# A change to a kernel

A Trainium2 kernel in raw Bass. Each change is traced through the code before it is run; then its result is given, and at the end why.

## The inputs

From the reference program:

~~~python
kernel_name = 'mk_perceiver_d2_seqx_r8_5f9300'
~~~

The reference program's inputs, by name, type and shape:

~~~text
x: float32 [2, 128, 256]
ctx_2048: float32 [2, 2048, 256]
L0_xattn_Wq: float32 [256, 256]
L0_xattn_Wk: float32 [256, 256]
L0_xattn_Wv: float32 [256, 256]
L0_attn_w_q: float32 [256, 2048]
L0_attn_b_q: float32 [2048]
L0_attn_w_k: float32 [256, 2048]
L0_attn_b_k: float32 [2048]
L0_attn_w_v: float32 [256, 2048]
L0_attn_b_v: float32 [2048]
L0_attn_w_o: float32 [2048, 256]
L0_attn_b_o: float32 [256]
L0_ffn_w1: float32 [682, 256]
L0_ffn_w3: float32 [682, 256]
L0_ffn_w2: float32 [256, 682]
L1_xattn_decay: float32 []
L1_xattn_W_in: float32 [256, 256]
L1_xattn_b_in: float32 [256]
L1_xattn_W_out: float32 [256, 256]
L1_xattn_b_out: float32 [256]
L1_xattn_gamma: float32 [256]
L1_xattn_beta: float32 [256]
L1_attn_W_mem: float32 [256, 288]
L1_attn_conv_k: float32 [4, 1, 288]
L1_attn_W_q: float32 [256, 512]
L1_attn_theta: float32 [1, 1, 32, 8, 8]
L1_attn_decay_slopes: float32 [28]
L1_attn_anchor_slopes: float32 [4]
L1_attn_score_scale: float32 [32]
L1_attn_W_re: float32 [32, 8, 48]
L1_attn_W_im: float32 [32, 8, 48]
L1_attn_norm_scale: float32 [1, 1, 32, 8]
L1_attn_W_out: float32 [768, 256]
L1_ffn_gate_w: float32 [16, 256]
L1_ffn_expert_gate_up: float32 [16, 352, 256]
L1_ffn_expert_down: float32 [16, 256, 176]
L1_ffn_shared_gate_up: float32 [1408, 256]
L1_ffn_shared_down: float32 [256, 704]
L1_ffn_shared_gate_vec: float32 [1, 256]
~~~

## The kernel

This version passes the check below. Parts that the changes do not touch are left out, as marked.

~~~python
from contextlib import ExitStack
import math
import concourse.bass as bass
from concourse import mybir
F32 = mybir.dt.float32
F16 = mybir.dt.float16
F32R = mybir.dt.float32r
U32 = mybir.dt.uint32
ALU = mybir.AluOpType
ACT = mybir.ActivationFunctionType
AX_X = mybir.AxisListType.X
P = 128
B, L, D = 2, 128, 256
KT = D // P
M = 2048
MB = M // P
NB = B * MB
XH, XD = 32, 8
GROUPS = XH // 4
SUBS = 4
ACC_BANKS = (7, 5)
CTX_SLOTS = V_SLOTS = P_SLOTS = 4
VP = 34
AH, AD = 16, 128
HID, HT_FFN = 682, 6
FCHUNK = HT_FFN * D // 4
CK, CH, CM = 32, 8, 8
NF = CK * CH * CM
FT = NF // P
CONV = 4
SW = 48
E, TOPK, EI = 16, 4, 176
SHARED = 4
UNITS = E + SHARED
ORDER = tuple(range(E, UNITS)) + tuple(range(E))
DT = 28
TWO_PI = 2.0 * math.pi
ARENA = 9792
ROUND_MAGIC = 1.5 * 2.0 ** 23
def build_program(nc, io):
    ctx = ExitStack()
    with ctx:
        sems = {}
        def sem(name):
            if name not in sems:
                sems[name] = ctx.enter_context(nc.semaphore(name))
            return sems[name]
        def sb(name, shape, dt=F32):
            return ctx.enter_context(nc.sbuf_tensor("sb_" + name, shape, dt))
        ps = ctx.enter_context(nc.psum_tensor("ps", [P, 8, 512], F32))
# ... lines 51 to 98 left out
        def cut(start, n):
            return arena[:, start:start + n]
        halves = sb("halves", [P, 4096], F32R)
        wkv_half = halves[:, 0:2048].rearrange("p (c k n) -> p c k n", c=2, k=KT)
        ctx_half = halves[:, 2048:3072].rearrange("p (s c k m) -> p s c k m", s=2, c=2, k=KT)
        HALF_PRODUCTS = ((0, 0), (1, 0), (0, 1))
        o = 0
        ctxT = cut(o, 4 * 256).rearrange("p (s k m) -> p s k m", s=4, k=KT); o += 1024
        kraw = cut(o, 512).rearrange("p (s n) -> p s n", s=2); o += 512
        kms = cut(o, 64).rearrange("p (s n) -> p s n", s=2); o += 64
# ... lines 109 to 156 left out
        LN_OF = {"xattn": 0, "attn": 1, "ffn": 2, "summary": 3, "summary2": 4, "phase": 5, "moe": 6}
        WARM = {0: 20, 1: 24, 2: 24, 5: 75, 6: 24}
        @block.sync
        def _(sp):
            sp.dma_start(x[:], io["x"].rearrange("b l d -> l b d")).then_inc(sem("x_loaded"), 16)
            sp.dma_start(id32[:], io["id32"]).then_inc(sem("x_loaded"), 16)
            sp.dma_start(ctxT[:, 0], io["ctx"][0]).then_inc(sem("ctx_loaded0"), 16)
            sp.dma_start(w_xq, io["w_xq"]).then_inc(sem("wq_loaded"), 16)
            sp.dma_start(decay[:], io["decay"]).then_inc(sem("decay_loaded"), 16)
            sp.dma_start(ctxT[:, 1], io["ctx"][1]).then_inc(sem("ctx_loaded1"), 16)
            sp.dma_start(id16[:], io["id16"]).then_inc(sem("id16_loaded"), 16)
            for s in range(2, CTX_SLOTS):
                sp.dma_start(ctxT[:, s], io["ctx"][s]).then_inc(sem(f"ctx_loaded{s}"), 16)
            rest = list(loads)
            for m in range(CTX_SLOTS, NB):
                sp.wait_ge(sem("ctx_weighted"), m - CTX_SLOTS + 1)
                sp.dma_start(ctxT[:, m % CTX_SLOTS], io["ctx"][m]).then_inc(sem(f"ctx_loaded{m % CTX_SLOTS}"), 16)
                if rest:
                    name, dst, src = rest.pop(0)
                    sp.dma_start(dst, src).then_inc(sem(name), 16)
            sp.wait_ge(sem("ctx_weighted"), NB)
            sp.wait_ge(sem("geo_summed"), 4)
            sp.dma_start(w_q4[:], io["w_q4"]).then_inc(sem("late_loaded"), 16)
            sp.wait_ge(sem("scores_done"), 2 * NB)
            sp.dma_start(w_ri[:], io["w_ri"]).then_inc(sem("w_ri_loaded"), 16)
            sp.dma_start(w_out2, io["w_out2"]).then_inc(sem("late_loaded"), 16)
# ... lines 183 to 225 left out
        Y_BANKS = (0, 7, 1)
# ... lines 227 to 229 left out
        H = cut(0, B * UNITS * EI).rearrange("p (b n) -> p b n", b=B)
        HT = cut(7040, 4 * 512).rearrange("p (s t b n) -> p s t b n", s=4, t=2, b=B)
# ... lines 232 to 243 left out
        def layer_norm(dve, k, add=None, src=x, normed=True, apart=False):
            def normalise(b):
                dve.wait_ge(sem("ln_rstd"), B * k + b + 1)
                nc.vector.tensor_scalar(xn[:, b], src[:, b], mv[:, b, 0:1], rstd[:, b:b + 1], ALU.subtract,
                                        ALU.mult).then_inc(sem("ln_normed"), 1)
# ... lines 249 to 255 left out
            if not normed:
                dve.wait_ge(sem("ln_stats"), B * (k + 1))
            for b in range(B if normed and not apart else 0):
                normalise(b)
        def ln_copy(dve, n, bank):
            dve.wait_ge(sem("ln_transposed"), n + 1)
            nc.vector.tensor_copy(xnT[:, :, :, 3:], ps[:, bank].rearrange("p (k b l) -> p k b l", k=KT, b=B)
                                  ).then_inc(sem("xnT_ready"), 1)
        def split_x(dve, half, bank, name):
            t = ps[:, bank].rearrange("p (k n) -> p k n", k=KT)
            high = half[:, 0] if half.dtype == F16 else half[:, 0].bitcast(F32)
            nc.vector.tensor_copy(half[:, 0], t).then_inc(sem(name + "_high"), 1)
            dve.wait_ge(sem(name + "_high"), 1)
            nc.vector.tensor_tensor(half[:, 1], t, high, ALU.subtract).then_inc(sem(name + "_low"), 1)
        def ln_rstd(act, k, batch=None):
            for b in range(B) if batch is None else (batch,):
                act.wait_ge(sem("ln_stats"), B * k + b + 1)
                nc.scalar.activation(lnv[:, b:b + 1], mv[:, b, 1:2], ACT.Ln, bias=1e-5).then_inc(sem("ln_log"), 1)
                act.wait_ge(sem("ln_log"), B * k + b + 1)
                nc.scalar.activation(rstd[:, b:b + 1], lnv[:, b:b + 1], ACT.Exp, scale=-0.5).then_inc(sem("ln_rstd"), 1)
        def keep_warm(n, bank):
            o = ones[:].bitcast(F16)
            for _ in range(n):
                nc.tensor.matmul(ps[:, bank, 0:256], o[:, 0:P], o, start=True, stop=True)
        def ln_transpose(pe, k, bank):
            if k == LN_OF["attn"]:
                pe.wait_ge(sem("heads_taken"), 1)
                keep_warm(WARM[k], 7)
            elif k != LN_OF["xattn"]:
                keep_warm(WARM[k], 0)
            for b in range(B):
                pe.wait_ge(sem("ln_normed"), B * (k - (k > LN_OF["summary2"])) + b + 1)
                for kt in range(KT):
                    i = nc.tensor.transpose(ps[:, bank, (kt * B + b) * P:(kt * B + b + 1) * P],
                                            xn[:, b, kt * P:(kt + 1) * P], id32[:])
            i.then_inc(sem("ln_transposed"), 1)
        steps = [0]
        def step(dve, ins):
            steps[0] += 1
            ins.then_inc(sem("dve_step"), 1)
            dve.wait_ge(sem("dve_step"), steps[0])
        def tensor_attention(pe):
            T = nc.tensor
            ln_transpose(pe, LN_OF["attn"], 7)
            pe.wait_ge(sem("w_attn"), loaded["w_attn"])
            def project_values(g):
                pe.wait_ge(sem("wv_low"), g + 1)
                if g:
                    pe.wait_ge(sem("v_copied"), g)
                for b in range(B):
                    for n, (c, d) in enumerate(HALF_PRODUCTS):
                        for kt in range(KT):
                            ins = T.matmul(ps[:, 2, b * 256:b * 256 + 256], xa_half[:, c, kt, b * P:b * P + P],
                                           wv_half[:, d, kt], start=(n + kt == 0), stop=(n == 2 and kt == KT - 1))
                ins.then_inc(sem("v_projected"), 1)
            for i in range(AH + 4):
                if i < AH:
# ... lines 313 to 315 left out
                    for w in range(2):
                        for n, (c, d) in enumerate(HALF_PRODUCTS):
                            if i == w == 0 and n != 1:
                                pe.wait_ge(sem(("xa_high", None, "xa_low")[n]), 1)
                            for kt in range(KT):
                                ins = T.matmul(ps[:, i % 2, w * 256:w * 256 + 256], qk_half[:, i % 2, c, w, kt],
                                               xa_half[:, d, kt], start=(n + kt == 0), stop=(n == 2 and kt == KT - 1))
                    ins.then_inc(sem("qk_projected"), 1)
                if i < AH and i % 2 == 0:
                    project_values(i // 2)
                h = i - 1
# ... lines 327 to 375 left out
        def output_head(pe, h):
            pe.wait_ge(sem("o_taken"), h + 1)
            for b in range(B):
                ins = nc.tensor.matmul(ps[:, 6 + b, 0:D], oT_at[:, h, b * P:b * P + P], w_o[:, h],
                                       start=(h == 0), stop=(h == AH - 1))
                if h == AH - 1:
                    ins.then_inc(sem("attn_out"), 1)
        def head_weights(i):
            return w_qkv[:, 0:2, :, i * AD:(i + 1) * AD]
        def head_high(act, i):
            if i >= 2:
                act.wait_ge(sem("qk_projected"), i - 1)
            for w in range(2):
                nc.scalar.copy(qk_half[:, i % 2, 0, w], head_weights(i)[:, w]).then_inc(sem("qk_high"), 1)
        def value_weights(g):
            return w_qkv[:, 2, :, g * 256:(g + 1) * 256]
        def values_high(act, g):
            if g:
                act.wait_ge(sem("v_projected"), g)
            nc.scalar.copy(wv_half[:, 0], value_weights(g)).then_inc(sem("wv_high"), 1)
        def pool_attention(pool):
            def head_low(i):
                pool.wait_ge(sem("qk_high"), 2 * (i + 1))
                for w in range(2):
                    ins = nc.gpsimd.tensor_tensor(qk_half[:, i % 2, 1, w], head_weights(i)[:, w],
                                                  qk_half[:, i % 2, 0, w].bitcast(F32), ALU.subtract)
                ins.then_inc(sem("qk_low"), 1)
            def values_low(g):
                pool.wait_ge(sem("wv_high"), g + 1)
                nc.gpsimd.tensor_tensor(wv_half[:, 1], value_weights(g), wv_half[:, 0].bitcast(F32), ALU.subtract
                                        ).then_inc(sem("wv_low"), 1)
# ... lines 407 to 413 left out
        def scalar_attention(act):
            act.wait_ge(sem("w_attn"), loaded["w_attn"])
            act.wait_ge(sem("kv_projected"), NB)
            ln_rstd(act, LN_OF["attn"], 0)
            head_high(act, 0)
# ... lines 419 to 432 left out
            def take_values(g):
                act.wait_ge(sem("v_projected"), g + 1)
                if g >= 4:
                    act.wait_ge(sem("o_summed"), 2 * g - 6)
                nc.scalar.copy(v_at[:, g % 4].rearrange("p b n -> p (b n)"), ps[:, 2]).then_inc(sem("v_copied"), 1)
            for i in range(AH + 2):
                if i < AH and i % 2 == 0:
                    take_values(i // 2)
                h = i - 1
# ... lines 442 to 450 left out
                if 0 <= h < AH:
                    act.wait_ge(sem("p_turned"), h + 1)
                    if h >= 2:
                        act.wait_ge(sem("o_summed"), h - 1)
                    nc.scalar.copy(pT_at[:, h % 2], ps[:, 4, 0:256].rearrange("p (b n) -> p b n", b=B)
                                   ).then_inc(sem("pT_taken"), 1)
                if i + 2 < AH:
# ... lines 458 to 460 left out
        def vector_attention(dve, add_previous):
            V = nc.vector
# ... lines 463 to 467 left out
            def ternary(w, s):
                n = slice(s * FCHUNK, (s + 1) * FCHUNK)
                if w + s:
                    dve.wait_ge(sem("ffn_ternary"), 4 * w + s)
                step(dve, V.tensor_scalar(below, w_ffn[:, w, n], fsc[:, w + 9:w + 10], None, ALU.is_lt))
                V.scalar_tensor_tensor(w_tern[w][:, n], w_ffn[:, w, n], fsc[:, w + 6:w + 7], below, ALU.is_gt,
                                       ALU.subtract).then_inc(sem("ffn_ternary"), 1)
            for i in range(AH + 3):
# ... lines 476 to 505 left out
                if i == 1:
                    dve.wait_ge(sem("ctx_weighted"), NB)
                    dve.wait_ge(sem("geo_summed"), 4)
                    V.tensor_reduce(gsum[:], gsums[:], AX_X, ALU.add).then_inc(sem("u_ready"), 1)
# ... lines 510 to 536 left out
            def add(b):
                dve.wait_ge(sem("attn_out"), b + 1)
                step(dve, V.tensor_tensor(x[:, b], x[:, b], ps[:, 6 + b, 0:D], ALU.add))
            return add
        def tensor_ffn(pe):
            T = nc.tensor
            ln_transpose(pe, LN_OF["ffn"], 0)
            pe.wait_ge(sem("ffn_ternary"), 12)
            for j in range(HT_FFN + 2):
# ... lines 546 to 557 left out
                if t >= 0:
                    pe.wait_ge(sem("g_split"), t + 1)
                    pe.wait_ge(sem("w2_ready"), 1)
                    for b in range(B):
                        for c in range(2):
                            i = T.matmul(ps[:, 5 + b, 0:D], g_half[:, t % 4, c, b * P:b * P + P],
                                         w2_tern[:, t * D:(t + 1) * D], start=(t + c == 0), stop=(t == HT_FFN - 1 and c == 1))
                    i.then_inc(sem("g_used"), 1)
        def scalar_ffn(act):
# ... lines 567 to 569 left out
            act.wait_ge(sem("ffn_ternary"), 12)
            nc.scalar.copy(w2_tern, w_tern[2]).then_inc(sem("w2_ready"), 1)
            for j in range(HT_FFN + 1):
                if j < HT_FFN:
# ... lines 574 to 579 left out
                if t >= 0:
                    act.wait_ge(sem("g_ready"), t + 1)
                    if t >= 4:
                        act.wait_ge(sem("g_used"), t - 3)
                    nc.scalar.copy(g_half[:, t % 4, 0], gT[:, t]).then_inc(sem("g_high"), 1)
        def vector_ffn(dve, add_previous):
            V = nc.vector
# ... lines 587 to 600 left out
            def add(b):
                step(dve, V.scalar_tensor_tensor(x[:, b], ps[:, 5 + b, 0:D], fsc[:, 5:6], x[:, b], ALU.mult, ALU.add))
            return add
        def vector_summary(dve, add_previous):
            V = nc.vector
            layer_norm(dve, LN_OF["summary"], add_previous)
            def add_summary(b):
                dve.wait_ge(sem("ln_normed"), B * LN_OF["summary"] + b + 1)
                step(dve, V.tensor_tensor(xn[:, b], xn[:, b], sumo[:, b], ALU.add))
            layer_norm(dve, LN_OF["summary2"], add_summary, xn, normed=False)
            def add(b):
                step(dve, V.scalar_tensor_tensor(xn[:, b], xn[:, b], mv[:, b, 0:1], vecs[:, 1], ALU.subtract, ALU.mult))
                dve.wait_ge(sem("ln_rstd"), B * LN_OF["summary2"] + b + 1)
                dve.wait_ge(sem("beta_added"), b + 1)
                step(dve, V.scalar_tensor_tensor(x[:, b], xn[:, b], rstd[:, b:b + 1], x[:, b], ALU.mult, ALU.add))
            return add
        def scalar_summary(act):
            nc.scalar.preload_act_table_set("natural_log_exp_and_others")
            ln_rstd(act, LN_OF["summary"])
            ln_rstd(act, LN_OF["summary2"])
        def tensor_phase(pe):
            T = nc.tensor
# ... lines 623 to 643 left out
            for j in range(FT + 2):
# ... lines 645 to 659 left out
                if t >= 0:
# ... lines 661 to 667 left out
                    if t == 4:
                        pe.wait_ge(sem("q4_taken"), 12)
                    if jj == 0 and kq >= 2:
                        pe.wait_ge(sem("y_scaled"), B * (kq - 1))
                    for b in range(B):
# ... lines 673 to 677 left out
            def turn_y(t):
                for u in range(2):
                    for b in range(B):
                        i = T.transpose(ps[:, Y_BANKS[t], (u * B + b) * P:(u * B + b + 1) * P],
                                        yv[:, b, (2 * t + u) * P:(2 * t + u + 1) * P], id32[:])
                i.then_inc(sem("y_turned"), 1)
            def sum_y(t):
                pe.wait_ge(sem("yT_taken"), t + 1)
                for b in range(B):
                    for u in range(2 * t, 2 * t + 2):
                        i = T.matmul(ps[:, 3 + b, 0:D], yT[:, u, b * P:b * P + P], w_out2[:, u], start=(u == 0), stop=(u == 5))
                    if t == 2:
                        i.then_inc(sem("phase_out"), 1)
# ... lines 691 to 701 left out
        def vector_phase(dve, add_previous):
            V = nc.vector
            layer_norm(dve, LN_OF["phase"], add_previous)
            ln_copy(dve, 3, 0)
            def turn(kq, b):
                return V.scalar_tensor_tensor(turns[:, kq % 2, b].rearrange("p (k m) -> p k m", m=CM),
                                              kv_z[:, b, kq * 64:kq * 64 + 64, None].to_broadcast([P, 64, CM]),
                                              1.0 / TWO_PI,
                                              theta[:, kq * 512:kq * 512 + 512].rearrange("p (k m) -> p k m", m=CM),
                                              ALU.mult, ALU.mult)
            def nearest(kq):
                s = kq % 2
                return V.tensor_scalar(frac[:, s], turns[:, s], ROUND_MAGIC, ROUND_MAGIC, ALU.add, ALU.subtract)
            def fraction(kq):
                s = kq % 2
                V.tensor_tensor(frac[:, s], turns[:, s], frac[:, s], ALU.subtract).then_inc(sem("frac_ready"), 1)
            def scale_y(kq, b):
                dve.wait_ge(sem("y_summed"), 4 * kq + 4)
                if kq >= 2:
                    dve.wait_ge(sem("y_gated"), B * (kq - 1))
                V.tensor_tensor(ysc[:, kq % 2, b], ps[:, 3 + 2 * (kq % 2) + b, 0:384].rearrange("p (k n) -> p k n", n=SW),
                                iden[:, b, kq * 8:kq * 8 + 8, None].to_broadcast([P, 8, SW]), ALU.mult
                                ).then_inc(sem("y_scaled"), 1)
            def take_y(t):
                dve.wait_ge(sem("y_turned"), t + 1)
                V.tensor_copy(yT[:, 2 * t:2 * t + 2], ps[:, Y_BANKS[t]].rearrange("p (u n) -> p u n", u=2)
                              ).then_inc(sem("yT_taken"), 1)
# ... lines 729 to 752 left out
            for j in range(FT):
# ... lines 754 to 762 left out
                if kq >= 2:
                    dve.wait_ge(sem("state_used"), 2 * j + 2)
                    V.tensor_tensor(pa[:, j % 3, 1, 0], pa[:, j % 3, 1, 0], pa[:, j % 3, 1, 1], ALU.add
                                    ).then_inc(sem("out_im"), 1)
                if kq < 2 and jj == 0:
                    dve.wait_ge(sem("cos_ready"), kq + 1)
                    for b in range(B):
                        i = turn(kq + 2, b)
                    step(dve, i)
                if kq < 2 and jj == 1:
                    nearest(kq + 2).then_inc(sem("nearest_ready"), 1)
                if kq and jj in (1, 3):
                    scale_y(kq - 1, jj // 2)
            for b in range(B):
# ... lines 777 to 784 left out
            def add(b):
                dve.wait_ge(sem("phase_out"), b + 1)
                step(dve, V.tensor_tensor(x[:, b], x[:, b], ps[:, 3 + b, 0:D], ALU.add))
            return add
        def scalar_phase(act):
# ... lines 790 to 805 left out
            def silu_y(kq):
                act.wait_ge(sem("y_scaled"), B * (kq + 1))
                if kq >= 2:
                    act.wait_ge(sem("y_gated"), B * (kq - 1))
                nc.scalar.activation(ysg[kq % 2], ysc[:, kq % 2, :, :, 24:48], ACT.Silu).then_inc(sem("y_silu"), 1)
            nc.scalar.preload_act_table_set("silu_and_others")
            def take_queries(kq):
                act.wait_ge(sem("q4_projected"), kq + 1)
                nc.scalar.copy(qf[kq][:, 0:2], ps[:, 3 + kq].rearrange("p (c n) -> p c n", c=2)).then_inc(sem("q4_taken"), 1)
                nc.scalar.activation(qf[kq][:, 2], ps[:, 3 + kq, 256:512], ACT.Copy, scale=-1.0).then_inc(sem("q4_taken"), 1)
                nc.scalar.copy(qf[kq][:, 3], ps[:, 3 + kq, 0:256]).then_inc(sem("q4_taken"), 1)
            waves(0)
            for kq in range(2):
# ... lines 819 to 828 left out
        def pool_phase(pool):
            G = nc.gpsimd
            def weigh(kq, c, made, weighted):
                pool.wait_ge(sem(made), kq + 1)
                if kq == 0:
                    pool.wait_ge(sem("pw_ready"), 1)
                r = cs[:, kq % 2, c].rearrange("p b (k n) -> p b k n", n=64)
                G.tensor_tensor(r, r, pw[:, :, kq * 8:kq * 8 + 8, None].to_broadcast([P, B, 8, 64]), ALU.mult
                                ).then_inc(sem(weighted), 1)
            def gate_y(kq):
                pool.wait_ge(sem("y_silu"), kq + 1)
                for b in range(B):
                    G.tensor_tensor(yv[:, b, kq * 192:kq * 192 + 192].rearrange("p (k n) -> p k n", n=24),
                                    ysc[:, kq % 2, b, :, 0:24], ysg[kq % 2][:, b], ALU.mult).then_inc(sem("y_gated"), 1)
            weigh(0, 1, "sin_ready", "im_weighted")
            for j in range(FT):
                kq, jj = j // 4, j % 4
                pool.wait_ge(sem("state_used"), 2 * j + 1)
                G.tensor_tensor(pa[:, j % 3, 0, 0], pa[:, j % 3, 0, 0], pa[:, j % 3, 0, 1], ALU.add
                                ).then_inc(sem("out_re"), 1)
                if jj == 2 and kq < 2:
                    pool.wait_ge(sem("nearest_ready"), kq + 1)
                    G.tensor_tensor(frac[:, kq % 2], turns[:, kq % 2], frac[:, kq % 2], ALU.subtract
                                    ).then_inc(sem("late_frac_ready"), 1)
                if jj == 0 and kq < 3:
                    weigh(kq + 1, 1, "sin_ready", "im_weighted")
                if jj == 1 and kq < 3:
                    weigh(kq + 1, 0, "cos_ready", "re_weighted")
                if jj == 3 and 1 <= kq < 3:
                    gate_y(kq - 1)
            gate_y(2)
        PAIRS = tuple(range(E * EI // P, DT, 2)) + tuple(range(0, E * EI // P, 2))
        def rows_of(t):
            return min(P, UNITS * EI - t * P)
        def units_of(n):
            last = PAIRS[n] + 1
            u = (last * P + rows_of(last) - 1) // EI
            return ORDER.index(u) + 1
        def unit_weights(k):
            u = ORDER[k]
            return w_gu[:, :, u * 2 * EI:(u + 1) * 2 * EI]
        def tensor_experts(pe):
            T = nc.tensor
# ... lines 872 to 881 left out
            def turn(n):
                pe.wait_ge(sem("h_ready"), B * units_of(n))
                if n >= 2:
                    pe.wait_ge(sem("HT_taken"), n - 1)
                for u in range(2):
                    t, w = PAIRS[n] + u, rows_of(PAIRS[n] + u)
                    for b in range(B):
                        i = T.transpose(ps[0:w, 6 + n % 2, (u * B + b) * P:(u * B + b + 1) * P],
                                        H[:, b, t * P:t * P + w], id32[:])
                i.then_inc(sem("H_turned"), 1)
            def down(n):
                pe.wait_ge(sem("HT_taken"), n + 1)
                if n == 0:
                    pe.wait_ge(sem("down_loaded"), 16)
                    pe.wait_ge(sem("logits_taken"), 1)
                for b in range(B):
                    for u in range(2):
                        t, w = PAIRS[n] + u, rows_of(PAIRS[n] + u)
                        i = T.matmul(ps[:, b, 0:D], HT[0:w, n % 4, u, b], w_down[0:w, t], start=(n + u == 0),
                                     stop=(n == DT // 2 - 1 and u == 1))
                    i.then_inc(sem("downed"), 1)
            for k in range(B * UNITS):
# ... lines 904 to 908 left out
                for n, (d, c) in enumerate(HALF_PRODUCTS):
                    if k == 0 and n != 1:
                        pe.wait_ge(sem(("xe_high", None, "xe_low")[n]), 1)
                    for kt in range(KT):
                        i = T.matmul(ps[:, 2 + k % 4, 0:2 * EI], xe_half[:, c, kt, b * P:b * P + P], gu_half[:, u % 2, d, kt],
                                     start=(n + kt == 0), stop=(n == 2 and kt == KT - 1))
                i.then_inc(sem("gu_projected"), 1)
                if b == B - 1:
                    while turned < DT // 2 and units_of(turned) <= u - 1:
                        turn(turned)
                        turned += 1
# ... lines 920 to 930 left out
        def unit_high(act, u):
            if u >= 2:
                act.wait_ge(sem("gu_projected"), B * (u - 1))
            nc.scalar.copy(gu_half[:, u % 2, 0], unit_weights(u)).then_inc(sem("gu_high"), 1)
        def pool_experts(pool):
            for u in range(UNITS):
                pool.wait_ge(sem("gu_high"), u + 1)
                nc.gpsimd.tensor_tensor(gu_half[:, u % 2, 1], unit_weights(u),
                                        gu_half[:, u % 2, 0].bitcast(F32), ALU.subtract).then_inc(sem("gu_low"), 1)
        def scalar_experts(act):
# ... lines 941 to 950 left out
            for k in range(B * UNITS):
# ... lines 952 to 955 left out
                if k % B == B - 1:
                    u = k // B
                    if u + 2 < UNITS:
                        unit_high(act, u + 2)
                    while evac < DT // 2 and units_of(evac) <= u - 1:
                        take_H(act, evac)
                        evac += 1
# ... lines 963 to 965 left out
        def take_H(act, n):
            act.wait_ge(sem("H_turned"), n + 1)
            if n >= 4:
                act.wait_ge(sem("downed"), B * (n - 3))
            if PAIRS[n] + 2 < DT:
                nc.scalar.copy(HT[:, n % 4].rearrange("p t b n -> p (t b n)"), ps[:, 6 + n % 2]).then_inc(sem("HT_taken"), 1)
            else:
                w = UNITS * EI - (DT - 1) * P
                nc.scalar.copy(HT[:, n % 4, 0].rearrange("p b n -> p (b n)"), ps[:, 6 + n % 2, 0:256]
                               ).then_inc(sem("HT_last"), 1)
                nc.scalar.copy(HT[0:w, n % 4, 1].rearrange("p b n -> p (b n)"), ps[0:w, 6 + n % 2, 256:512]
                               ).then_inc(sem("HT_taken"), 1)
        def vector_experts(dve, add_previous):
            V = nc.vector
# ... lines 980 to 992 left out
            def rank(b):
                step(dve, V.max(top[:, b], ex[:, b, 0:16]))
                step(dve, V.max_index(topi[:, b], top[:, b], ex[:, b, 0:16]))
# ... lines 996 to 1020 left out
        def tensor_rest(pe):
            for part in (tensor_attention, tensor_ffn, tensor_phase, tensor_experts):
                part(pe)
        def scalar_rest(act):
            for part in (scalar_attention, scalar_ffn, scalar_summary, scalar_phase, scalar_experts):
                part(act)
        def vector_rest(dve, add_context):
            add = add_context
            for part in (vector_attention, vector_ffn, vector_summary, vector_phase, vector_experts):
                add = part(dve, add)
        def pool_rest(pool):
            G = nc.gpsimd
# ... lines 1033 to 1049 left out
        def _(dve):
            V = nc.vector
# ... lines 1052 to 1060 left out
            def decay_rate():
                dve.wait_ge(sem("decay_exp"), 1)
                step(dve, V.tensor_scalar(dec[:, 1:2], dec[:, 0:1], 1.0, None, ALU.add))
                step(dve, V.reciprocal(dec[:, 2:3], dec[:, 1:2]))
            def decay_weights(t):
                first = geo[:, t * P - 1:t * P] if t else 0.0
                V.tensor_tensor_scan(geo[:, t * P:(t + 1) * P], dec[:, 2:3].to_broadcast([P, P]),
                                     ones[:, 0:1].to_broadcast([P, P]), first, ALU.mult, ALU.add
                                     ).then_inc(sem("geo_ready"), 1)
                dve.wait_ge(sem("geo_ready"), t + 1)
            def mean_squares_q(b):
                dve.wait_ge(sem("q_squared"), b + 1)
                V.tensor_reduce(qms[:, b], qsq[:, b].rearrange("p (h d) -> p h d", d=XD), AX_X, ALU.add
                                ).then_inc(sem("q_meansq"), 1)
            def norm_q(b):
                dve.wait_ge(sem("q_rstd"), b + 1)
                step(dve, V.tensor_tensor(xn[:, b].rearrange("p (h d) -> p h d", d=XD),
                                          qraw[:, b].rearrange("p (h d) -> p h d", d=XD),
                                          qrs[:, b, :, None].to_broadcast([P, XH, XD]), ALU.mult))
            def pack_q(b):
                qn = xn[:, b]
                pack = qpack[:, b].rearrange("p (h s r d) -> p h s r d", s=2, r=2, d=XD)
                qn3 = qn.rearrange("p (h d) -> p h d", d=XD)
                step(dve, V.tensor_copy(pack[:, :, 0, 0], qn3))
                step(dve, V.tensor_tensor(pack[:, :, 1, 0], qn3, pack[:, :, 0, 0], ALU.subtract))
                V.tensor_copy(pack[:, :, :, 1], pack[:, :, :, 0]).then_inc(sem("q_packed"), 1)
            def take_q(b):
                dve.wait_ge(sem("q_transposed"), b + 1)
                V.tensor_copy(qT_x[:, b], ps[:, 7].bitcast(F16).rearrange("p (g n) -> p g n", g=GROUPS)
                              ).then_inc(sem("q_ready"), 1)
            def take_k(t):
                dve.wait_ge(sem("kv_projected"), t + 1)
                V.tensor_copy(kraw[:, t % 2], ps[:, 7, 0:256]).then_inc(sem("k_taken"), 1)
            def take_v(t):
                if t >= V_SLOTS:
                    dve.wait_ge(sem("pv_done"), SUBS * (t - V_SLOTS + 1))
                for r in range(2):
                    i = V.tensor_copy(v_sb[:, t % V_SLOTS, :, 25 * r:25 * r + 8],
                                      ps[:, 7, 256 + 128 * r:384 + 128 * r].rearrange("p (h d) -> p h d", d=XD))
                i.then_inc(sem("kv_taken"), 1)
            def mean_squares(t):
                dve.wait_ge(sem("k_squared"), t + 1)
                V.tensor_reduce(kms[:, t % 2], ksq[:, t % 2].rearrange("p (h d) -> p h d", d=XD), AX_X, ALU.add
                                ).then_inc(sem("k_meansq"), 1)
# ... lines 1105 to 1113 left out
                pack = kpack[:, t % 2].rearrange("p (h s r d) -> p h s r d", s=2, r=2, d=XD)
                V.tensor_copy(pack[:, :, 0, 0], knb).then_inc(sem("k_high"), 1)
                dve.wait_ge(sem("k_high"), t + 1)
                V.tensor_tensor(pack[:, :, 0, 1], knb, pack[:, :, 0, 0], ALU.subtract).then_inc(sem("k_low"), 1)
                dve.wait_ge(sem("k_low"), t + 1)
                halves_of = kpack[:, t % 2].rearrange("p (h s c) -> p h s c", s=2, c=16)
                V.tensor_copy(halves_of[:, :, 1], halves_of[:, :, 0]).then_inc(sem("k_packed"), 1)
            def take_keys(t):
                dve.wait_ge(sem("k_transposed"), t + 1)
                if t >= 2:
                    dve.wait_ge(sem("scores_done"), 2 * (t - 1))
                V.tensor_copy(kT[:, t % 2], ps[:, 7 if t else 5].bitcast(F16).rearrange("p (g m) -> p g m", g=GROUPS)
                              ).then_inc(sem("k_ready"), 1)
            def take_acc(b):
                dve.wait_ge(sem("pv_done"), SUBS * MB * (b + 1))
                for c in range(2):
                    V.tensor_copy(accs[:, b, c * 256:(c + 1) * 256], ps[:, 6, c * 256:(c + 1) * 256]
                                  ).then_inc(sem("acc_taken"), 1)
            dve.wait_ge(sem("wkv_high"), 1)
            V.tensor_tensor(wkv_half[:, 1], w_xkv, wkv_half[:, 0].bitcast(F32), ALU.subtract).then_inc(sem("wkv_split"), 1)
            mean_squares_q(0)
            take_k(0)
            norm_q(0)
            mean_squares(0)
            pack_q(0)
            take_v(0)
            pack_keys(0)
            take_k(1)
            take_keys(0)
            take_v(1)
            mean_squares(1)
            pack_keys(1)
            decay_rate()
            decay_weights(0)
            decay_weights(1)
            for t in range(NB):
                if t + 2 < MB:
                    decay_weights(t + 2)
                if t + 2 < NB:
                    take_k(t + 2)
                    take_v(t + 2)
                    mean_squares(t + 2)
                if t == 6:
                    take_q(1)
                if t + 1 < NB:
                    take_keys(t + 1)
                if t == MB:
                    take_acc(0)
                if t + 2 < NB:
                    pack_keys(t + 2)
                if t == 1:
                    mean_squares_q(1)
                if MB <= t < MB + 4:
                    n = t - MB
                    V.tensor_reduce(gsums[:, n:n + 1], geo[:, n * 512:(n + 1) * 512], AX_X, ALU.add
                                    ).then_inc(sem("geo_summed"), 1)
            def add_context(b):
                if b == 1:
                    take_acc(1)
                dve.wait_ge(sem("acc_transposed"), b + 1)
                t = ps[:, ACC_BANKS[b]].rearrange("p (j g r c) -> p j g r c", j=4, g=4, r=2)
                step(dve, V.reciprocal(rden[:, b].rearrange("p (h o) -> p h o", o=1),
                                       ps[:, ACC_BANKS[b]].rearrange("p (h c) -> p h c", c=16)[:, :, 8:9]))
                rd = rden[:, b].rearrange("p (j g r) -> p j g r", j=4, g=4)
                heads = xn[:, b].rearrange("p (r g j d) -> p r j g d", r=2, g=4, j=4)
                for r in range(2):
                    i = V.tensor_tensor(heads[:, r], t[:, :, :, r, 0:8],
                                        rd[:, :, :, r, None].to_broadcast([P, 4, 4, XD]), ALU.mult)
                i.then_inc(sem("heads_taken"), 1)
                dve.wait_ge(sem("heads_taken"), b + 1)
                step(dve, V.tensor_tensor(x[:, b], x[:, b], xn[:, b], ALU.add))
            vector_rest(dve, add_context)
        @block.gpsimd
        def _(pool):
            G = nc.gpsimd
            def square_keys(t):
                pool.wait_ge(sem("k_taken"), t + 1)
                G.tensor_tensor(ksq[:, t % 2], kraw[:, t % 2], kraw[:, t % 2], ALU.mult).then_inc(sem("k_squared"), 1)
            def split_context(t):
                pool.wait_ge(sem(f"ctx_loaded{t % CTX_SLOTS}"), 16 * (t // CTX_SLOTS + 1))
                if t >= 2:
                    pool.wait_ge(sem("kv_projected"), t - 1)
                G.tensor_copy(ctx_half[:, t % 2, 0], ctxT[:, t % CTX_SLOTS]).then_inc(sem("ctx_high"), 1)
                pool.wait_ge(sem("ctx_high"), t + 1)
                G.tensor_tensor(ctx_half[:, t % 2, 1], ctxT[:, t % CTX_SLOTS], ctx_half[:, t % 2, 0].bitcast(F32),
                                ALU.subtract).then_inc(sem("ctx_split"), 1)
            def weigh_context(t):
                pool.wait_ge(sem("geo_ready"), min(t + 1, MB))
                g = geo[:, None, (t % MB) * P:(t % MB + 1) * P].to_broadcast([P, KT, P])
                if t % MB == 0:
                    G.tensor_tensor(uacc[:, t // MB], ctxT[:, t % CTX_SLOTS], g, ALU.mult).then_inc(sem("ctx_weighted"), 1)
                    return
                pool.wait_ge(sem("ctx_weighted"), t)
                G.tensor_tensor(gprod[:], ctxT[:, t % CTX_SLOTS], g, ALU.mult).then_inc(sem("ctx_weighed"), 1)
                pool.wait_ge(sem("ctx_weighed"), t - t // MB)
                G.tensor_tensor(uacc[:, t // MB], uacc[:, t // MB], gprod[:], ALU.add).then_inc(sem("ctx_weighted"), 1)
            def pack_q1():
                b = 1
                pool.wait_ge(sem("q_rstd"), 2)
                qn = xn[:, b]
                G.tensor_tensor(qn.rearrange("p (h d) -> p h d", d=XD), qraw[:, b].rearrange("p (h d) -> p h d", d=XD),
                                qrs[:, b, :, None].to_broadcast([P, XH, XD]), ALU.mult).then_inc(sem("q1_normed"), 1)
                pool.wait_ge(sem("q1_normed"), 1)
                pack = qpack[:, b].rearrange("p (h s r d) -> p h s r d", s=2, r=2, d=XD)
                qn1 = qn.rearrange("p (h d) -> p h d", d=XD)
                for r in range(2):
                    G.tensor_copy(pack[:, :, 0, r], qn1).then_inc(sem("q1_high"), 1)
                pool.wait_ge(sem("q1_high"), 2)
                for r in range(2):
                    i = G.tensor_tensor(pack[:, :, 1, r], qn1, pack[:, :, 0, r], ALU.subtract)
                i.then_inc(sem("q1_packed"), 1)
            split_context(0)
            split_context(1)
            split_context(2)
            square_keys(1)
            split_context(3)
            weigh_context(0)
            weigh_context(1)
            for t in range(2, NB):
                square_keys(t)
                if t + 2 < NB:
                    split_context(t + 2)
                weigh_context(t)
                if t == 4:
                    pack_q1()
            pool_rest(pool)
        @block.scalar
        def _(act):
            act.dma_start(w_xkv, io["w_xkv"]).then_inc(sem("wkv_loaded"), 16)
            nc.scalar.preload_act_table_set("natural_log_exp_and_others")
            ln_rstd(act, LN_OF["xattn"])
            act.wait_ge(sem("wkv_loaded"), 16)
            nc.scalar.copy(wkv_half[:, 0], w_xkv).then_inc(sem("wkv_high"), 1)
            act.wait_ge(sem("decay_loaded"), 16)
            nc.scalar.activation(dec[:, 0:1], decay[:], ACT.Exp, scale=-1.0).then_inc(sem("decay_exp"), 1)
            def take_queries(b):
                act.wait_ge(sem("q_projected"), b + 1)
                nc.scalar.activation(qsq[:, b], ps[:, 1 + b, 0:256], ACT.Square).then_inc(sem("q_squared"), 1)
                nc.scalar.copy(qraw[:, b], ps[:, 1 + b, 0:256]).then_inc(sem("q_copied"), 1)
            def q_rstd(b):
                act.wait_ge(sem("q_meansq"), b + 1)
                nc.scalar.activation(qrs[:, b], qms[:, b], ACT.Ln, bias=1e-6, scale=1.0 / XD).then_inc(sem("q_log"), 1)
                act.wait_ge(sem("q_log"), b + 1)
                if b == 0:
                    act.wait_ge(sem("q_copied"), 1)
                nc.scalar.activation(qrs[:, b], qrs[:, b], ACT.Exp, scale=-0.5).then_inc(sem("q_rstd"), 1)
            take_queries(0)
            q_rstd(0)
            act.wait_ge(sem("k_taken"), 1)
            nc.scalar.activation(ksq[:, 0], kraw[:, 0], ACT.Square).then_inc(sem("k_squared"), 1)
            take_queries(1)
            def key_rstd(t):
                act.wait_ge(sem("k_meansq"), t + 1)
                nc.scalar.activation(kln, kms[:, t % 2], ACT.Ln, bias=1e-6, scale=1.0 / XD).then_inc(sem("k_log"), 1)
                act.wait_ge(sem("k_log"), t + 1)
                nc.scalar.activation(krs[:, t % 2], kln, ACT.Exp, scale=-0.5).then_inc(sem("k_rstd"), 1)
            def exps(n):
                act.wait_ge(sem("scores_done"), n // 2 + 1)
                if n >= P_SLOTS:
                    act.wait_ge(sem("pv_done"), n - P_SLOTS + 1)
                bank = 2 * (n % 3)
                nc.scalar.activation(probs[:, n % P_SLOTS].rearrange("p a g n -> p a (g n)"), ps[:, bank:bank + 2],
                                     ACT.Exp, scale=XD ** -0.5).then_inc(sem("exp_done"), 1)
            key_rstd(0)
            act.wait_ge(sem("q_transposed"), 1)
            nc.scalar.copy(qT_x[:, 0], ps[:, 4].bitcast(F16).rearrange("p (g n) -> p g n", g=GROUPS)
                           ).then_inc(sem("q_ready"), 1)
            key_rstd(1)
            for t in range(NB):
                for c in range(SUBS):
                    exps(SUBS * t + c)
                    if c == 1 and t + 2 < NB:
                        key_rstd(t + 2)
                    if t == 2 and c == 0:
                        q_rstd(1)
            scalar_rest(act)
        @block.tensor
        def _(pe):
            T = nc.tensor
            def project(t):
                pe.wait_ge(sem("ctx_split"), t + 1)
                if t >= 1:
                    pe.wait_ge(sem("kv_taken"), t)
                if t >= 3:
                    pe.wait_ge(sem("k_ready"), t - 1)
                for n, (c, d) in enumerate(HALF_PRODUCTS):
                    if t == 0 and n != 1:
                        pe.wait_ge(sem(("wkv_high", None, "wkv_split")[n]), 1)
                    for kt in range(KT):
                        i = T.matmul(ps[:, 7], ctx_half[:, t % 2, c, kt], wkv_half[:, d, kt], start=(n + kt == 0),
                                     stop=(n == 2 and kt == KT - 1))
                i.then_inc(sem("kv_projected"), 1)
            def turn_keys(t):
                pe.wait_ge(sem("k_packed"), t + 1)
                if t >= 1:
                    pe.wait_ge(sem("kv_taken"), min(t + 2, NB))
                if t == 7:
                    pe.wait_ge(sem("q_ready"), 2)
                out = ps[:, 7 if t else 5].bitcast(F16)
                for g in range(GROUPS):
                    i = T.transpose(out[:, g * P:(g + 1) * P], kpack[:, t % 2, g * P:(g + 1) * P], id16[:])
                i.then_inc(sem("k_transposed"), 1)
            def turn_queries(b, bank):
                for g in range(GROUPS):
                    i = T.transpose(ps[:, bank].bitcast(F16)[:, g * P:(g + 1) * P], qpack[:, b, g * P:(g + 1) * P], id16[:])
                i.then_inc(sem("q_transposed"), 1)
            def scores(p):
                t, half = p // 2, p % 2
                pe.wait_ge(sem("k_ready"), t + 1)
                if p:
                    pe.wait_ge(sem("exp_done"), 2 * p - 1)
                for gg in range(4):
                    for j in range(4):
                        rows, n = slice(32 * j, 32 * j + 32), 2 * p + j // 2
                        i = T.matmul(ps[:, 2 * (n % 3) + j % 2, gg * P:(gg + 1) * P], kT[rows, t % 2, 4 * half + gg],
                                     qT_x[rows, t // MB, 4 * half + gg], start=True, stop=True)
                i.then_inc(sem("scores_done"), 1)
            def values(n):
                t, half = n // SUBS, n % SUBS // 2
                pe.wait_ge(sem("exp_done"), n + 1)
                head = slice(0, 9) if half == 0 else slice(9, VP)
                m = head.stop - head.start
                for a in range(2):
                    j = 2 * (n % 2) + a
                    for gg in range(4):
                        i = T.matmul(ps[32 * gg:32 * gg + m, 6, j * P:(j + 1) * P], v_sb[:, t % V_SLOTS, 4 * gg + j, head],
                                     probs[:, n % P_SLOTS, a, gg], start=False, stop=False, skip_group_check=True)
                i.then_inc(sem("pv_done"), 1)
            def turn_acc(b):
                for j in range(4):
                    if j % 2 == 0:
                        pe.wait_ge(sem("acc_taken"), 2 * b + j // 2 + 1)
                    i = T.transpose(ps[:, ACC_BANKS[b], j * P:(j + 1) * P], accs[:, b, j * P:(j + 1) * P], id32[:])
                i.then_inc(sem("acc_transposed"), 1)
            def open_acc():
                T.matmul(ps[:, 6], zer[:, 0:128], zer, start=True, stop=False, skip_group_check=True)
            pe.wait_ge(sem("ones_set"), 1)
            keep_warm(WARM[LN_OF["xattn"]], 0)
            pe.wait_ge(sem("x_loaded"), 32)
            ln_transpose(pe, LN_OF["xattn"], 0)
            pe.wait_ge(sem("xnT_ready"), 1)
            pe.wait_ge(sem("wq_loaded"), 16)
            for b in range(B):
                for kt in range(KT):
                    i = T.matmul(ps[:, 1 + b, 0:256], xnT[:, kt, b, 3:], w_xq[:, kt], start=(kt == 0), stop=(kt == KT - 1))
                i.then_inc(sem("q_projected"), 1)
                if b == 0:
                    project(0)
            pe.wait_ge(sem("zeros_set"), 1)
            open_acc()
            pe.wait_ge(sem("id16_loaded"), 16)
            pe.wait_ge(sem("q_packed"), 1)
# ... lines 1366 to 1369 left out
            pe.wait_ge(sem("q_copied"), 2)
            for t in range(NB):
                scores(2 * t)
                if t == 0:
# ... lines 1374 to 1381 left out
                if t == 6:
                    pe.wait_ge(sem("q1_packed"), 1)
                    pe.wait_ge(sem("kv_taken"), t + 3)
                    turn_queries(1, 7)
                if t + 1 < NB:
                    turn_keys(t + 1)
                else:
# ... lines 1389 to 1395 left out
                values(SUBS * t)
                if t != MB and t + 3 < NB:
                    project(t + 3)
            values(SUBS * NB - 3)
            values(SUBS * NB - 2)
            values(SUBS * NB - 1)
            turn_acc(1)
            tensor_rest(pe)
def layout(inputs):
    import numpy as np
    f = {k: np.asarray(v) for k, v in inputs.items()}
    A = {}
    def tiles(a):
        return a.reshape(-1, P, a.shape[-1]).transpose(1, 0, 2)
    def rows(a):
        return np.broadcast_to(a.reshape(1, -1), (P, a.size))
    def padded(a, n):
        return np.concatenate([a, np.zeros((n - a.shape[0],) + a.shape[1:], a.dtype)])
    A["x"] = f["x"]
    c = f["ctx_2048"][:, ::-1].reshape(B, MB, P, KT, P)
    A["ctx"] = c.transpose(0, 1, 4, 3, 2).reshape(NB, P, KT, P)
    A["w_xq"] = tiles(f["L0_xattn_Wq"].T)
    kv = np.concatenate([f["L0_xattn_Wk"], f["L0_xattn_Wv"]])
# ... lines 1419 to 1461 left out
def kernel(**inputs):
    import concourse.bacc as bacc
    from concourse.bass_utils import run_bass_kernel_spmd
    nc = bacc.Bacc("TRN2", target_bir_lowering=False, num_devices=1)
    io, arrays = {}, {}
    for name, a in layout(inputs).items():
        arrays[f"in_{name}"] = a
        io[name] = nc.dram_tensor(f"in_{name}", a.shape, mybir.dt.from_np(a.dtype), kind="ExternalInput").ap()
    io["out"] = nc.dram_tensor("out", (B, L, D), F32, kind="ExternalOutput").ap()
    build_program(nc, io)
    return run_bass_kernel_spmd(nc, [arrays], core_ids=[0]).results[0]["out"]
~~~

## The check

Each version is built for the chip and then run in the instruction-level simulator with its race detector on. The run must end, and the outputs must be finite and agree with the reference within bounds. A version can fail by a data race, a semaphore race, a deadlock, NaN or inf, wrong values, a read of memory that it has not written, or a refusal by the build. The simulator fills memory that was never written with NaN and refuses most reads of bytes that still belong to an earlier tile.

## Change 1, to the kernel above

~~~diff
--- before.py
+++ after.py
@@ -1191,9 +1191,10 @@
                 G.tensor_tensor(ksq[:, t % 2], kraw[:, t % 2], kraw[:, t % 2], ALU.mult).then_inc(sem("k_squared"), 1)
             def split_context(t):
                 pool.wait_ge(sem(f"ctx_loaded{t % CTX_SLOTS}"), 16 * (t // CTX_SLOTS + 1))
-                if t >= 2:
-                    pool.wait_ge(sem("kv_projected"), t - 1)
-                G.tensor_copy(ctx_half[:, t % 2, 0], ctxT[:, t % CTX_SLOTS]).then_inc(sem("ctx_high"), 1)
+                if t < 4:
+                    if t >= 2:
+                        pool.wait_ge(sem("kv_projected"), t - 1)
+                    G.tensor_copy(ctx_half[:, t % 2, 0], ctxT[:, t % CTX_SLOTS]).then_inc(sem("ctx_high"), 1)
                 pool.wait_ge(sem("ctx_high"), t + 1)
                 G.tensor_tensor(ctx_half[:, t % 2, 1], ctxT[:, t % CTX_SLOTS], ctx_half[:, t % 2, 0].bitcast(F32),
                                 ALU.subtract).then_inc(sem("ctx_split"), 1)
@@ -1267,6 +1268,10 @@
                 nc.scalar.activation(kln, kms[:, t % 2], ACT.Ln, bias=1e-6, scale=1.0 / XD).then_inc(sem("k_log"), 1)
                 act.wait_ge(sem("k_log"), t + 1)
                 nc.scalar.activation(krs[:, t % 2], kln, ACT.Exp, scale=-0.5).then_inc(sem("k_rstd"), 1)
+            def split_high(t):
+                act.wait_ge(sem(f"ctx_loaded{t % CTX_SLOTS}"), 16 * (t // CTX_SLOTS + 1))
+                act.wait_ge(sem("kv_projected"), t - 1)
+                nc.scalar.copy(ctx_half[:, t % 2, 0], ctxT[:, t % CTX_SLOTS]).then_inc(sem("ctx_high"), 1)
             def exps(n):
                 act.wait_ge(sem("scores_done"), n // 2 + 1)
                 if n >= P_SLOTS:
@@ -1282,6 +1287,8 @@
             for t in range(NB):
                 for c in range(SUBS):
                     exps(SUBS * t + c)
+                    if c == 3 and 4 <= t + 3 < NB:
+                        split_high(t + 3)
                     if c == 1 and t + 2 < NB:
                         key_rstd(t + 2)
                     if t == 2 and c == 0:
~~~

### Trace

1. Inventory of the diff.
- Hunk 1, `split_context(t)` on GpSimd: the `kv_projected` wait and the high-half `tensor_copy` into `ctx_half[:, t % 2, 0]` with its `ctx_high` increment are kept only for `t < 4`. The wait on `ctx_high` for `t + 1` and the low-half subtract with `ctx_split` stay for every t.
- Hunk 2, new `split_high(t)` on ScalarE: waits on `ctx_loaded{t % 4}` and `kv_projected`, copies `ctxT[:, t % 4]` to `ctx_half[:, t % 2, 0]`, increments `ctx_high`.
- Hunk 3, the ScalarE loop: after `exps(SUBS * t + 3)`, `split_high(t + 3)` is called when `4 <= t + 3 < NB`.

2. Constants and counts. `MB = M // P` = 16 and `NB = B * MB` = 32. GpSimd makes the high halves for t = 0..3, four increments. ScalarE calls `split_high` at loop t = 1..28, so tiles 4..31, 28 increments. The total is 32, and the last GpSimd wait is for 32. No tile is missed or doubled.

3. Operands of the new copy. It reads the SBUF slice `ctxT[:, t % 4]` and writes the F32R slice `ctx_half[:, t % 2, 0]`, each [128, 2, 128]. ScalarE already writes an F32R tile from SBUF in `nc.scalar.copy(wkv_half[:, 0], w_xkv)`. ScalarE has SBUF read and write ports. The shapes agree, and nothing here gives the build a reason to refuse.

4. Does `ctx_high` now have two producers whose increments can mix? GpSimd increments 1..4. The first ScalarE increment is for tile 4, after `ctx_loaded0 >= 32`. That second load on slot 0 is issued by sync only after `ctx_weighted >= 1`, which comes from `weigh_context(0)`. GpSimd issues that after `split_context(3)`, which has already waited for `ctx_high >= 4`. So the fifth increment follows every earlier wait. After that only ScalarE increments. This ordering holds.

5. Is `ctx_half[:, t % 2, 0]` free when ScalarE overwrites it? For tile 4 the wait is `kv_projected >= 3`, meaning `project(2)`, the last matmul reader of slot 0, is complete. `project(2)` itself waited for `ctx_split >= 3`, so the low-half subtract that read the high half is complete too. For tile 31 it is `kv_projected >= 30`, reached by `project(29)`, the same slot 1. The low half `ctx_half[:, t % 2, 1]` is written after `ctx_high >= t + 1`, which carries the same order through ScalarE. The direct wait was removed from GpSimd but reaches it through that semaphore.

6. Is the source slot stable? `ctxT` slot 0 is reloaded for tile 8 after `ctx_weighted >= 5`. `weigh_context(4)` sits behind `split_context(4)` in program order, which has waited for `ctx_high >= 5`, so ScalarE's read of tile 4 is done. The reload cannot overtake the new read.

7. Can every engine still advance? GpSimd previously made the high half itself, with nothing needed from ScalarE's score loop. It now waits in the middle of its queue for a ScalarE instruction. GpSimd's order is:
`split_context(0)`, `(1)`, `(2)`, `square_keys(1)`, `split_context(3)`, `weigh_context(0)`, `weigh_context(1)`, then loop t = 2: `square_keys(2)`, `split_context(4)`, `weigh_context(2)`; loop t = 3: `square_keys(3)`, `split_context(5)`, and so on.
In `split_context(4)` the line `pool.wait_ge(sem("ctx_high"), t + 1)` wants 5. GpSimd has given 4. The fifth must be `split_high(4)`.

8. Where does ScalarE stand before `split_high(4)`? It is reached at loop t = 1, c = 3. Earlier in the same trip, at c = 1, the line `if c == 1 and t + 2 < NB: key_rstd(t + 2)` runs `key_rstd(3)`. Its first line is `act.wait_ge(sem("k_meansq"), t + 1)`, here 4. That wait sits in ScalarE's stream before c = 2 and c = 3.

9. Who brings `k_meansq` to 4? VectorE's `mean_squares(3)`, called at its loop t = 1 (`t + 2` = 3). Its first line is `dve.wait_ge(sem("k_squared"), t + 1)`, here 4. The `k_squared` increments are: one from ScalarE's `ACT.Square` on `ksq[:, 0]`, one from `square_keys(1)`, one from `square_keys(2)`, one from `square_keys(3)`. The fourth is `square_keys(3)`.

10. Where is `square_keys(3)`? At GpSimd's loop t = 3, behind `split_context(4)` of loop t = 2. The chain closes:
- GpSimd in `split_context(4)` waits for `ctx_high` 5, which needs ScalarE's `split_high(4)`;
- ScalarE in `key_rstd(3)` waits for `k_meansq` 4, which needs VectorE's `mean_squares(3)`;
- VectorE waits for `k_squared` 4, which needs GpSimd's `square_keys(3)`, behind the first wait.
With `ctx_high` at 4, `k_meansq` at 3 and `k_squared` at 3, none can move.

11. Could a schedule avoid the ring? Each wait blocks its own engine's later instructions, and all three links are fixed program order. DMA timing and engine speeds do not enter. The same ring would recur at any later trip: `key_rstd(t + 2)` at c = 1 precedes `split_high(t + 3)` at c = 3, while `square_keys(t + 2)` follows `split_context(t + 3)`. The left-out lines of the tensor block and `pack_keys` lie on other engines or after these waits. The printed producers of `k_squared` already account for each tile exactly once, in step with `mean_squares`.

12. What about TensorE? `exps(7)` needs `scores_done >= 4` and `pv_done >= 4`. The calls for `scores(3)` and `values(3)` are in left-out lines, so that side is not traced. It does not matter, since ScalarE never gets past c = 1. `project(4)` then waits for `ctx_split >= 5`, which never comes.

13. Weighing. The two-producer semaphore, the slot reuse and the source lifetime are all ordered by printed waits. The three-engine ring is certain on every schedule and is met first, at tile 4. The forecast is that the run stops without ending, with GpSimd, ScalarE and VectorE each held by another.

Verdict before the run: it deadlocks (chance of passing: 2 in 100).

### Result

The version deadlocked.

~~~text
DeadlockException: Deadlock detected!
simulate(): machine quiescent with 9 timeline(s) still parked — deadlock:
  Core 0: PL waits for ACT, ACT waits for DVE, DVE waits for PL.
  Core 0: PL is stuck at I-1617 (TensorTensor, kernel.py:1199): ctx_high (Sem215) is 4 and must be >= 5. ACT I-2163 (TensorCopy, kernel.py:1274) would add 1, but comes 7 instructions after I-2152, where ACT is stuck; 27 more instructions would add to it.
  Core 0: ACT is stuck at I-2152 (Activation, kernel.py:1268): k_meansq (Sem144) is 3 and must be >= 4. DVE I-260 (TensorReduce, kernel.py:1103) would add 1, but DVE is stuck at it; 28 more instructions would add to it.
  Core 0: DVE is stuck at I-260 (TensorReduce, kernel.py:1103): k_squared (Sem143) is 3 and must be >= 4. PL I-1624 (TensorTensor, kernel.py:1191) would add 1, but comes 4 instructions after I-1617, where PL is stuck; 28 more instructions would add to it.
  Core 0: SP is stuck at I-68 (DMACopy, kernel.py:173): ctx_weighted (Sem108) is 2 and must be >= 3. PL I-1622 (TensorTensor, kernel.py:1210) would add 1, but comes 3 instructions after I-1617, where PL is stuck; 29 more instructions would add to it.
  Core 0: PE is stuck at I-3489 (EventSemaphore, just before kernel.py:1310): ctx_split (Sem216) is 4 and must be >= 5. PL I-1617 (TensorTensor, kernel.py:1199) would add 1, but PL is stuck at i
~~~

## Trying a fix

Steps 7 to 10 found it: ctx_high at 4 of 5, k_meansq and k_squared each at 3 of 4. The line placing split_high(t + 3) at c == 3, behind key_rstd(t + 2), set it off. The repair must issue it before that call; c == 0 suffices.

~~~diff
--- before.py
+++ after.py
@@ -1288,5 +1288,5 @@
                 for c in range(SUBS):
                     exps(SUBS * t + c)
-                    if c == 3 and 4 <= t + 3 < NB:
+                    if c == 0 and 4 <= t + 3 < NB:
                         split_high(t + 3)
                     if c == 1 and t + 2 < NB:
~~~

At trip t, split_high(t + 3) needs project(t + 1) and a reload released by weigh_context(t - 1), both from earlier trips. Then split_context(t + 3) frees square_keys(t + 2), mean_squares(t + 2) and key_rstd(t + 2). The 32 increments and slot guards are unchanged. The risk is the left-out TensorE lines around t == MB, where project(19) is likely called; split_high(19) itself needs only project(17) and exps(64) before it. Chance of passing: 90 in 100.

The patched version passed the check.

The run confirms that the ring is gone in the simulator; the patched version was not run on a chip. The patch cures the fault and keeps the move to ScalarE, but three `exps` calls per trip now queue behind the copy. "must issue it before that call" is too strong: GpSimd could issue `square_keys(t + 1)` ahead of `split_context(t + 2)` (untested). "needs only" omits `ctx_loaded3` at 80. "both from earlier trips" does not hold for the first copies: `weigh_context(0)` and `weigh_context(1)`, needed at t = 1 and 2, stand before GpSimd's loop, and the call of `project(2)`, needed at t = 1, is in left-out lines. `project(19)` rests on left-out lines, as the forecast says.

## Why change 1 failed

The rule comes from the code: an increment must not stand behind a wait on its own engine that depends on it. Before the change GpSimd made every high half itself, so its `ctx_high` wait needed only its own copy, already issued ahead of it. A chip would hang too (not run): the Trainium skill's page on debugging hangs names unsatisfiable semaphore waits as a cause.

The trace in hindsight. The forecast was right, and steps 7 to 10 decided it. Step 11 has two false phrases. One says that the left-out lines of `pack_keys` lie on other engines or after these waits: `pack_keys(0)` to `pack_keys(2)` run on VectorE ahead of `mean_squares(3)`. The message shows VectorE past them, so the forecast stands. The other is "recur at any later trip". `split_high` runs only to t = 28, so at t = 29 `key_rstd(31)` has no copy behind it; the right range is t = 2 to 28. Step 7 is also wrong to say that the old copy had "nothing needed from ScalarE's score loop": `split_context(5)` waited for `project(3)`, which TensorE issues behind `values(0)`, and that waits for `exps(0)`. Such waits reached only work that stood ahead of the ring, so the forecast stands. Step 12 left `scores(3)` and `values(3)` untraced, as left-out lines; the result shows ScalarE stuck before `exps(7)`, which needs them. The patched version supports steps 4 to 6 in the simulator: two producers of `ctx_high` and the slot reuse raised no race there.

To carry over. When part of a stage moves to another engine, list the waits that stand ahead of its new place in that engine's stream, and check that none depends on work that the old engine issues only after waiting for the moved part.
